# A change to a kernel

A Trainium2 kernel in Tile. Each change is traced through the code before it is run; then its result is given, and at the end why.

## The kernel

This version passes the check below.

~~~python
import math
from contextlib import ExitStack
import concourse.bass as bass
import concourse.tile as tile
from concourse import bass_isa, mybir
from concourse.masks import make_identity
from concourse._compat import with_exitstack
F32 = mybir.dt.float32
F16 = mybir.dt.float16
BF16 = mybir.dt.bfloat16
I32 = mybir.dt.int32
AF = mybir.ActivationFunctionType
ALU = mybir.AluOpType
AX = mybir.AxisListType
PSUM = bass.MemoryType.PSUM
LN_EPS = 1e-05
RMS_EPS = 1.1920929e-07
SINK_ITERS = 50
KN = dict(HP=100, SP=3, GL=2, OL=3, AB=25, PR="QOKGXFCS", EH="V", MP=0, L2="S", XL=2, SL=0, SM="V", CO=1,
          TG="k:k q:q g:g po:o pt:o p1:m p2:m p3:m lg:m l2:m y:y", TB="k:1 q:1 g:1 o:2 m:1 y:1")
QB = 11
QSCALE = float(2**QB)
LNQ = QB * math.log(2.0)
EXPMASK = 0x7F800000
@with_exitstack
def kernel_body(ctx: ExitStack, tc: tile.TileContext, x, cx, wqT, wkT, wvT, woT, bo, gvec,
                          w24T, base24, gate, wb, out):
    nc = tc.nc
    V, S, G, T, D = nc.vector, nc.scalar, nc.gpsimd, nc.tensor, nc.sync
    NB, C, N = x.shape
    P = 128
    NC = C // P
    NJ = 2
    H = N // NJ
    NA = H // P
    HID = wqT.shape[1]
    NI = HID // P
    NH = 8
    DH = HID // NH
    NO = 24
    NS = 8
    cp = ctx.enter_context(tc.tile_pool(name="cp", bufs=1))
    sp = ctx.enter_context(tc.tile_pool(name="sp", bufs=1))
    pp = ctx.enter_context(tc.tile_pool(name="pp", bufs=1, space=PSUM))
    def st(shape, dt, tag, name, bufs):
        return sp.tile(shape, dt, tag=tag, name=name, bufs=bufs)
    def pt(shape, use, name):
        tag = TG[use]
        return pp.tile(shape, F32, tag=tag, name=name, bufs=TB[tag])
    TG = dict(e.split(":") for e in KN["TG"].split())
    TB = {a: int(n) for a, n in (e.split(":") for e in KN["TB"].split())}
    S.preload_act_table_set("natural_log_exp_and_others")
    ident = cp.tile([P, P], F32, tag="ident", name="ident")
    make_identity(nc, ident)
    sel = cp.tile([2 * NO, NO], F32, tag="sel", name="sel")
    D.dma_start(out=sel[0:NO, :], in_=ident[0:NO, 0:NO])
    D.dma_start(out=sel[NO:2 * NO, :], in_=ident[0:NO, 0:NO])
    wq = cp.tile([P, NC, HID], F32, tag="wq", name="wq")
    D.dma_start(out=wq, in_=wqT.rearrange("(c p) h -> p c h", p=P))
    wv = cp.tile([P, NC, HID], F32, tag="wv", name="wv")
    wo = cp.tile([P, NI, C], F32, tag="wo", name="wo")
    wkh = cp.tile([P, NC, HID], F16, tag="wkh", name="wkh")
    wkl = cp.tile([P, NC, HID], F16, tag="wkl", name="wkl")
    wbh = cp.tile([P, 4, HID], F16, tag="wbh", name="wbh")
    wbl = cp.tile([P, 4, HID], F16, tag="wbl", name="wbl")
    w24 = cp.tile([P, N // P, 2 * NO], F16, tag="w24", name="w24")
    bo8 = cp.tile([P, C], F32, tag="bo8", name="bo8")
    g16 = cp.tile([P, NC], F32, tag="g16", name="g16")
    bas = cp.tile([P, NO], F32, tag="bas", name="bas")
    gg = cp.tile([P, 1], F32, tag="gg", name="gg")
    og = cp.tile([P, 1], F32, tag="og", name="og")
    nhalf = cp.tile([P, 4], F32, tag="nhalf", name="nhalf")
    G.memset(nhalf, -0.5)
    zero4 = cp.tile([P, NA], F32, tag="zero4", name="zero4")
    G.memset(zero4, 0.0)
    ws = {}
    def pow2_scale(amax, expo, name, clamp=(2.0**-60, 2.0**60)):
        t = cp.tile([P, 3], F32, tag=name, name=name)
        V.tensor_scalar(t[:, 0:1], amax, clamp[0], clamp[1], ALU.max, ALU.min)
        V.tensor_single_scalar(t[:, 0:1].bitcast(I32), t[:, 0:1].bitcast(I32), EXPMASK, ALU.bitwise_and)
        V.tensor_scalar(t[:, 2:3], t[:, 0:1], float(2.0**-expo), None, ALU.mult)
        V.reciprocal(t[:, 1:2], t[:, 2:3])
        return t[:, 1:2], t[:, 2:3]
    def split_weight(src, parts, hi, lo, name, free):
        am = cp.tile([P, 2], F32, tag=name + "m", name=name + "m")
        V.tensor_reduce(am[:, 0:1], src, AX.XY, ALU.max, apply_absolute_value=True)
        G.partition_all_reduce(am[:, 1:2], am[:, 0:1], P, bass_isa.ReduceOp.max)
        s, inv = pow2_scale(am[:, 1:2], 11, name + "s")
        V.tensor_scalar(hi, src, s, None, ALU.mult)
        V.scalar_tensor_tensor(lo, src, s, hi, ALU.mult, ALU.subtract)
        ws[name] = inv
    wktmp = st([P, NC, HID], F32, "e32", "wktmp", 1)
    D.dma_start(out=wktmp, in_=wkT.rearrange("(c p) h -> p c h", p=P))
    split_weight(wktmp, NC, wkh, wkl, "wk", HID)
    def load_rest():
        D.dma_start(out=wv, in_=wvT.rearrange("(c p) h -> p c h", p=P))
        D.dma_start(out=wo, in_=woT.rearrange("(i p) o -> p i o", p=P))
        S.dma_start(out=bo8, in_=bo)
        S.dma_start(out=g16, in_=gvec.rearrange("(c p) -> p c", p=P))
        S.dma_start(out=bas, in_=base24)
        S.dma_start(out=gg, in_=gate)
        V.tensor_single_scalar(bo8, bo8, 0.125, ALU.mult)
        V.tensor_single_scalar(g16, g16, math.sqrt(C), ALU.mult)
        e = cp.tile([P, 4], F32, tag="sg", name="sg")
        V.tensor_scalar(e[:, 0:1], gg, -1.0, 80.0, ALU.mult, ALU.min)
        S.activation(e[:, 1:2], e[:, 0:1], AF.Exp)
        V.tensor_single_scalar(e[:, 2:3], e[:, 1:2], 1.0, ALU.add)
        V.reciprocal(gg, e[:, 2:3])
        V.tensor_mul(og, gg, e[:, 1:2])
        wbt = st([P, 2, HID], F32, "q32", "wbt0", 2)
        wbt2 = st([P, 2, HID], F32, "q32", "wbt1", 2)
        wr = wb.rearrange("(k p) h -> p k h", p=P)
        am = cp.tile([P, 4], F32, tag="wbm", name="wbm")
        for q, t in enumerate((wbt, wbt2)):
            D.dma_start(out=t, in_=wr[:, 2 * q:2 * q + 2, :])
            V.tensor_reduce(am[:, q:q + 1], t, AX.XY, ALU.max, apply_absolute_value=True)
        V.tensor_max(am[:, 2:3], am[:, 0:1], am[:, 1:2])
        G.partition_all_reduce(am[:, 3:4], am[:, 2:3], P, bass_isa.ReduceOp.max)
        s, inv = pow2_scale(am[:, 3:4], 11, "wbs")
        ws["wb"] = inv
        for q, t in enumerate((wbt, wbt2)):
            hi, lo = wbh[:, 2 * q:2 * q + 2, :], wbl[:, 2 * q:2 * q + 2, :]
            V.tensor_scalar(hi, t, s, None, ALU.mult)
            V.scalar_tensor_tensor(lo, t, s, hi, ALU.mult, ALU.subtract)
        wt = st([P, N // P, NO], F32, "q32", "w24t", 2)
        D.dma_start(out=wt, in_=w24T.rearrange("(a p) m -> p a m", p=P))
        split_weight(wt, N // P, w24[:, :, 0:NO], w24[:, :, NO:2 * NO], "w24", NO)
    cdiag = []
    for q in range(2):
        t = cp.tile([P, P], F32, tag=f"cdiag{q}", name=f"cdiag{q}")
        G.memset(t, 0.0)
        cdiag.append(t)
    B = [dict() for _ in range(NB)]
    def ctx_load(b, j):
        t = st([P, NC, H], F32, "c32", f"c32_{b}_{j}", 1)
        D.dma_start(out=t, in_=cx[b, :, j * H:(j + 1) * H].rearrange("(c p) n -> p c n", p=P))
        B[b][("c32", j)] = t
    def ctx_prep(b, j):
        t = B[b].pop(("c32", j))
        sm = st([P, 12], F32, "csm", f"csm_{b}_{j}", 4)
        ch = st([P, NC, 2, H], F16, "ch", f"ch_{b}_{j}", 2)
        S.activation(ch[:, :, 0, :], t, AF.Square, accum_out=sm[:, 0:1])
        G.partition_all_reduce(sm[:, 1:2], sm[:, 0:1], P, bass_isa.ReduceOp.add)
        V.tensor_scalar(sm[:, 2:3], sm[:, 1:2], 2.0**-60, 2.0**100, ALU.max, ALU.min)
        V.tensor_scalar(sm[:, 2:3].bitcast(I32), sm[:, 2:3].bitcast(I32), 1, EXPMASK,
                        ALU.logical_shift_right, ALU.bitwise_and)
        V.tensor_scalar(sm[:, 3:4], sm[:, 2:3], float(2.0**(127 - 64 - 9 - 4)), None, ALU.mult)
        V.reciprocal(sm[:, 4:5], sm[:, 3:4])
        V.tensor_mul(sm[:, 5:6], sm[:, 3:4], ws["wk"])
        ct = st([P, 2, NA, C], F16, "ct", f"ct_{b}_{j}", 2)
        for c in range(NC):
            S.activation(ch[:, c, 0, :], t[:, c, :], AF.Copy, scale=sm[:, 4:5])
            V.scalar_tensor_tensor(ch[:, c, 1, :], t[:, c, :], sm[:, 4:5], ch[:, c, 0, :], ALU.mult, ALU.subtract)
            D.dma_start_transpose(out=ct.rearrange("p h a c -> p (h a) c")[:, :, c * P:(c + 1) * P],
                                  in_=ch[:, c].rearrange("p h n -> p (h n)"))
        B[b][("ch", j)], B[b][("ct", j)], B[b][("csm", j)] = ch, ct, sm
    def k_step(b, i, j):
        ch, sm = B[b][("ch", j)], B[b][("csm", j)]
        ps = pt([P, H], "k", f"pk_{b}_{i}_{j}")
        hs = slice(i * P, (i + 1) * P)
        for q in range(H // 512):
            ns = slice(q * 512, (q + 1) * 512)
            n = 0
            for c in range(NC):
                for w, r in ((wkh, 0), (wkh, 1), (wkl, 0)):
                    T.matmul(ps[:, ns], lhsT=w[:, c, hs], rhs=ch[:, c, r, ns], start=(n == 0), stop=(n == 5))
                    n += 1
        if j == 0:
            kb = st([P, 12], F32, "kb", f"kb_{b}_{i}", 8)
            B[b][("kb", i)] = kb
        kb = B[b][("kb", i)]
        with tc.high_priority(KN["HP"]):
            V.tensor_reduce(kb[:, 4 + j:5 + j], ps, AX.X, ALU.max, negate=True)
            V.tensor_scalar(kb[:, j:j + 1], kb[:, 4 + j:5 + j], sm[:, 5:6], LNQ, ALU.mult, ALU.add)
            e = st([P, H], F32, "e32", f"e32_{b}_{i}_{j}", 1)
            S.activation(e, ps, AF.Exp, bias=kb[:, j:j + 1], scale=sm[:, 5:6], accum_out=kb[:, 2 + j:3 + j])
        eh = st([P, 2, H], F16, "eh", f"eh_{b}_{i}_{j}", 1)
        if KN["EH"] == "X":
            S.activation(eh[:, 0, :], ps, AF.Exp, bias=kb[:, j:j + 1], scale=sm[:, 5:6])
        elif KN["EH"] == "S":
            S.copy(eh[:, 0, :], e)
        else:
            V.tensor_copy(eh[:, 0, :], e)
        G.tensor_tensor(eh[:, 1, :], e, eh[:, 0, :], ALU.subtract)
        eT = st([P, 2 * NA, P], F16, "eT", f"eT_{b}_{i}_{j}", 2)
        D.dma_start_transpose(out=eT, in_=eh.rearrange("p h n -> p (h n)"))
        B[b][("eT", i, j)] = eT
    def g_step(b, i, j):
        eT, ct = B[b].pop(("eT", i, j)), B[b][("ct", j)]
        ps = pt([P, C], "g", f"pg_{b}_{i}_{j}")
        n = 0
        for a in range(NA):
            for w, r in ((0, 0), (0, 1), (1, 0)):
                T.matmul(ps, lhsT=eT[:, w * NA + a, :], rhs=ct[:, r, a, :],
                         start=(n == 0), stop=(n == 3 * NA - 1))
                n += 1
        with tc.high_priority(KN["HP"]):
            if j == 0:
                if i == 0:
                    B[b]["p32"] = st([P, NI, C], F32, "p32", f"p32_{b}", 1)
                    B[b]["pm"] = st([P, 12], F32, "pm", f"pm_{b}", 3)
                S.copy(B[b]["p32"][:, i, :], ps)
            else:
                row_end(b, i, ps)
    def row_end(b, i, ps):
        kb = B[b].pop(("kb", i))
        p32, pm = B[b]["p32"], B[b]["pm"]
        V.tensor_tensor(kb[:, 6:7], kb[:, 0:1], kb[:, 1:2], ALU.min)
        V.tensor_scalar(kb[:, 4:6], kb[:, 0:2], kb[:, 6:7], None, ALU.subtract)
        S.activation(kb[:, 7:9], kb[:, 4:6], AF.Exp, scale=-1.0)
        V.tensor_mul(kb[:, 9:10], kb[:, 7:8], kb[:, 2:3])
        V.scalar_tensor_tensor(kb[:, 9:10], kb[:, 8:9], kb[:, 3:4], kb[:, 9:10], ALU.mult, ALU.add)
        V.reciprocal(kb[:, 10:11], kb[:, 9:10])
        V.tensor_single_scalar(kb[:, 10:11], kb[:, 10:11], 0.125, ALU.mult)
        for j in range(NJ):
            V.tensor_scalar(kb[:, j:j + 1], kb[:, 7 + j:8 + j], B[b][("csm", j)][:, 3:4], kb[:, 10:11],
                            ALU.mult, ALU.mult)
        gs = st([P, C], F32, "r1", f"gs_{b}_{i}", 2)
        V.tensor_scalar(gs, p32[:, i, :], kb[:, 0:1], None, ALU.mult)
        V.scalar_tensor_tensor(gs, ps, kb[:, 1:2], gs, ALU.mult, ALU.add)
        p1 = pt([P, 512], "p1", f"p1_{b}_{i}")
        for c in range(NC):
            T.transpose(p1[:, c * P:(c + 1) * P], gs[:, c * P:(c + 1) * P], ident)
        gt = st([P, NC, P], F32, "r1", f"gt_{b}_{i}", 2)
        S.copy(gt.rearrange("p c h -> p (c h)"), p1[:, :C])
        p2 = pt([P, 512], "p2", f"p2_{b}_{i}")
        for c in range(NC):
            T.matmul(p2[:, :P], lhsT=wv[:, c, i * P:(i + 1) * P], rhs=gt[:, c, :], start=(c == 0), stop=(c == NC - 1))
        cd = cdiag[i % 2]
        for q in range(2):
            hs = slice(q * DH, (q + 1) * DH)
            V.tensor_copy(cd[hs, hs], p2[hs, hs])
        p3 = pt([P, 512], "p3", f"p3_{b}_{i}")
        T.matmul(p3[:, :C], lhsT=cd, rhs=wo[:, i, :], start=True, stop=True)
        V.tensor_tensor(p32[:, i, :], p3[:, :C], bo8, ALU.add)
        V.tensor_reduce(pm[:, i:i + 1], p32[:, i, :], AX.X, ALU.max, apply_absolute_value=True)
        if i == NI - 1:
            V.tensor_reduce(pm[:, 4:5], pm[:, 0:4], AX.X, ALU.max)
            G.partition_all_reduce(pm[:, 5:6], pm[:, 4:5], P, bass_isa.ReduceOp.max)
            V.tensor_scalar(pm[:, 6:7], pm[:, 5:6], 2.0**-50, 2.0**60, ALU.max, ALU.min)
            V.tensor_single_scalar(pm[:, 6:7].bitcast(I32), pm[:, 6:7].bitcast(I32), EXPMASK, ALU.bitwise_and)
            V.tensor_single_scalar(pm[:, 7:8], pm[:, 6:7], float(2.0**-11), ALU.mult)
            V.reciprocal(pm[:, 8:9], pm[:, 7:8])
            V.tensor_single_scalar(pm[:, 9:10], pm[:, 8:9], 1e-12 * QSCALE, ALU.mult)
            V.tensor_mul(pm[:, 10:11], pm[:, 9:10], pm[:, 9:10])
            ph = st([P, NI, C], F16, "ph", f"ph_{b}", 1)
            pl = st([P, NI, C], F16, "pl", f"pl_{b}", 1)
            S.activation(ph, p32, AF.Copy, scale=pm[:, 8:9])
            V.scalar_tensor_tensor(pl.rearrange("p i c -> p (i c)"), p32.rearrange("p i c -> p (i c)"),
                                   pm[:, 8:9], ph.rearrange("p i c -> p (i c)"), ALU.mult, ALU.subtract)
            B[b]["ph"], B[b]["pl"] = ph, pl
    def x_load(b):
        t = st([P, NC, N], F32, "x", f"x_{b}", 4)
        for c in range(NC):
            D.dma_start(out=t[:, c, :], in_=x[b, c * P:(c + 1) * P, :])
        B[b]["x"] = t
    def ln_stats(b, t, tag):
        sm = st([P, 16], F32, tag, f"{tag}_{b}", 4)
        for c in range(NC):
            bs = st([P, N // 512, 6], F32, "bns", f"bns_{tag}_{b}_{c}", 2)
            for q in range(N // 512):
                V.bn_stats(bs[:, q, :], t[:, c, q * 512:(q + 1) * 512])
            V.bn_aggr(sm[:, 2 * c:2 * c + 2], bs.rearrange("p q s -> p (q s)"))
        mv = sm[:, 0:4].rearrange("p (c s) -> p c s", s=2)
        V.tensor_single_scalar(sm[:, 4:6].unsqueeze(2), mv[:, :, 0:1], -1.0, ALU.mult)
        V.tensor_single_scalar(sm[:, 6:8].unsqueeze(2), mv[:, :, 1:2], LN_EPS, ALU.add)
        G.tensor_tensor(sm[:, 8:10], sm[:, 6:8], nhalf[:, 0:2], ALU.pow)
        return sm
    def ln_stats2(b):
        sm = st([P, 16], F32, "ln2", f"ln2_{b}", 4)
        t = B[b]["x"]
        V.tensor_reduce(sm[:, 4:6], B[b].pop("xs"), AX.X, ALU.add)
        V.tensor_single_scalar(sm[:, 4:6], sm[:, 4:6], -1.0 / N, ALU.mult)
        mv = sm[:, 0:4].rearrange("p (c s) -> p c s", s=2)
        V.tensor_single_scalar(mv[:, :, 0:1], sm[:, 4:6].unsqueeze(2), -1.0, ALU.mult)
        for c in range(NC):
            junk = st([P, 2 * H], BF16, "fh", f"jk_{b}_{c}", 1)
            S.activation(junk, t[:, c, :], AF.Square, bias=sm[:, 4 + c:5 + c], accum_out=sm[:, 6 + c:7 + c])
        V.tensor_single_scalar(mv[:, :, 1:2], sm[:, 6:8].unsqueeze(2), 1.0 / N, ALU.mult)
        V.tensor_single_scalar(sm[:, 6:8].unsqueeze(2), mv[:, :, 1:2], LN_EPS, ALU.add)
        G.tensor_tensor(sm[:, 8:10], sm[:, 6:8], nhalf[:, 0:2], ALU.pow)
        return sm
    def x_stats(b):
        B[b]["ln1"] = ln_stats(b, B[b]["x"], "ln1")
    def xh_step(b, q):
        t, sm = B[b]["x"], B[b]["ln1"]
        xh = st([P, NC, 256], F32, "xh", f"xh_{b}_{q}", 2)
        for c in range(NC):
            G.tensor_scalar(xh[:, c, :], t[:, c, q * 256:(q + 1) * 256], sm[:, 4 + c:5 + c], sm[:, 8 + c:9 + c],
                            ALU.add, ALU.mult)
        B[b][("xh", q)] = xh
    def q_step(b, s):
        xh = B[b].pop(("xh", s))
        q32 = st([P, 2, HID], F32, "q32", f"q32_{b}_{s}", 2)
        qs = st([P, 4, 2, NH], F32, "qs", f"qs_{b}_{s}", 4)
        for t in range(2):
            off = t * P
            ps = pt([P, HID], "q", f"pq_{b}_{s}_{t}")
            for c in range(NC):
                T.matmul(ps, lhsT=xh[:, c, off:off + P], rhs=wq[:, c, :], start=(c == 0), stop=(c == NC - 1))
            with tc.high_priority(KN["HP"]):
                V.tensor_reduce(qs[:, 0, t, :], ps.rearrange("p (h d) -> p h d", d=DH), AX.X, ALU.max, negate=True)
                for h in range(NH):
                    hs = slice(h * DH, (h + 1) * DH)
                    S.activation(q32[:, t, hs], ps[:, hs], AF.Exp, bias=qs[:, 0, t, h:h + 1],
                                 accum_out=qs[:, 1, t, h:h + 1])
        V.reciprocal(qs[:, 2], qs[:, 1])
        V.tensor_single_scalar(qs[:, 3], qs[:, 2], QSCALE, ALU.mult)
        qv = q32.rearrange("p t (h d) -> p (t h) d", d=DH)
        G.tensor_tensor(qv, qv, qs[:, 3].rearrange("p t h -> p (t h)").unsqueeze(2).to_broadcast([P, 2 * NH, DH]),
                        ALU.mult)
        qh = st([P, 2, 2, HID], F16, "qh", f"qh_{b}_{s}", 1)
        V.tensor_copy(qh[:, 0], q32)
        G.tensor_tensor(qh[:, 1], q32, qh[:, 0], ALU.subtract)
        qT = st([P, 2, 2, NI, P], F16, "qT", f"qT_{b}_{s}", 2)
        D.dma_start_transpose(out=qT.rearrange("p w t i n -> p (w t i) n"), in_=qh.rearrange("p w t n -> p (w t n)"))
        B[b][("qT", s)] = qT
    def o_step(b, s):
        qT, ph, pl, pm = B[b].pop(("qT", s)), B[b]["ph"], B[b]["pl"], B[b]["pm"]
        ps = pt([P, 2, C], "po", f"po_{b}_{s}")
        for t in range(2):
            n = 0
            for i in range(NI):
                for w, r in ((0, ph), (0, pl), (1, ph)):
                    T.matmul(ps[:, t, :], lhsT=qT[:, w, t, i, :], rhs=r[:, i, :],
                             start=(n == 0), stop=(n == 3 * NI - 1))
                    n += 1
        with tc.high_priority(KN["HP"]):
            om = st([P, 6], F32, "om", f"om_{b}_{s}", 4)
            ot = st([P, 2, C], F32, "ot", f"ot_{b}_{s}", 1)
            for t in range(2):
                S.activation(ot[:, t, :], ps[:, t, :], AF.Square, accum_out=om[:, t:t + 1])
            V.tensor_scalar(om[:, 2:4], om[:, 0:2], pm[:, 10:11], None, ALU.max)
            G.tensor_tensor(om[:, 4:6], om[:, 2:4], nhalf[:, 0:2], ALU.pow)
            for t in range(2):
                S.activation(ot[:, t, :], ps[:, t, :], AF.Copy, scale=om[:, 4 + t:5 + t])
            p2 = pt([P, NC, 2, P], "pt", f"pt_{b}_{s}")
            for c in range(NC):
                for t in range(2):
                    T.transpose(p2[:, c, t, :], ot[:, t, c * P:(c + 1) * P], ident)
            xt = B[b]["x"]
            for c in range(NC):
                xs = xt[:, c, s * 256:(s + 1) * 256]
                acc = {}
                if KN["L2"] == "S":
                    if (s, c) == (0, 0):
                        B[b]["xs"] = st([P, NC, NS], F32, "xs", f"xs_{b}", 4)
                    acc = dict(accum_out=B[b]["xs"][:, c, s:s + 1])
                V.scalar_tensor_tensor(xs, p2[:, c].rearrange("p t n -> p (t n)"), g16[:, c:c + 1], xs, ALU.mult, ALU.add,
                                       **acc)
    def f_norm(b):
        sm = ln_stats2(b) if KN["L2"] == "S" else ln_stats(b, B[b]["x"], "ln2")
        B[b]["ln2"] = sm
        V.tensor_mul(sm[:, 10:12], sm[:, 6:8], sm[:, 8:10])
        V.tensor_mul(sm[:, 12:14], sm[:, 8:10], sm[:, 8:10])
        V.tensor_mul(sm[:, 12:14].unsqueeze(2), sm[:, 12:14].unsqueeze(2),
                     sm[:, 0:4].rearrange("p (c s) -> p c s", s=2)[:, :, 1:2])
        V.tensor_single_scalar(sm[:, 12:14], sm[:, 12:14], RMS_EPS, ALU.add)
        G.tensor_tensor(sm[:, 14:16], sm[:, 12:14], nhalf[:, 0:2], ALU.pow)
        V.tensor_scalar(sm[:, 14:16], sm[:, 14:16], ws["w24"], None, ALU.mult)
        B[b]["lg"] = st([P, NC, NO], F32, "lg", f"lg_{b}", 3)
    def f_logit(b, c, j):
        xt, sm = B[b]["x"], B[b]["ln2"]
        xs = xt[:, c, j * H:(j + 1) * H]
        G.tensor_scalar(xs, xs, sm[:, 4 + c:5 + c], sm[:, 8 + c:9 + c], ALU.add, ALU.mult)
        yh = st([P, 2, H], F16, "fh", f"yh_{b}_{c}_{j}", 1)
        S.copy(yh[:, 0, :], xs)
        G.tensor_tensor(yh[:, 1, :], xs, yh[:, 0, :], ALU.subtract)
        yT = st([P, 2, NA, P], F16, "fT", f"yT_{b}_{c}_{j}", 1)
        D.dma_start_transpose(out=yT.rearrange("p h a t -> p (h a) t"), in_=yh.rearrange("p h n -> p (h n)"))
        if j == 0:
            B[b][("pl", c)] = pt([P, 512], "lg", f"plg_{b}_{c}")
        ps = B[b][("pl", c)]
        pv = ps[:2 * NO, 0:2 * P].rearrange("p (h t) -> p h t", h=2)
        for a in range(NA):
            T.matmul(pv, lhsT=w24[:, j * NA + a, :], rhs=yT[:, :, a, :],
                     start=(j == 0 and a == 0), stop=(j == NJ - 1 and a == NA - 1))
        if j == NJ - 1:
            B[b].pop(("pl", c))
            with tc.high_priority(KN["HP"]):
                l = st([2 * NO, 2, P], F32, "r1", f"l48_{b}_{c}", 2)
                S.copy(l, pv)
                p2 = pt([P, 512], "l2", f"pl2_{b}_{c}")
                for w in range(2):
                    T.matmul(p2[:, :NO], lhsT=l[:, w, :], rhs=sel, start=(w == 0), stop=(w == 1))
                V.scalar_tensor_tensor(B[b]["lg"][:, c, :], p2[:, :NO], sm[:, 14 + c:15 + c], bas, ALU.mult, ALU.add)
    skz = cp.tile([P, 2 * NC, 4, 4], F32, tag="skz", name="skz")
    skw = cp.tile([P, 2 * NC, 4, 4], F32, tag="skw", name="skw")
    sku = cp.tile([P, 6, 2 * NC, 4], F32, tag="sku", name="sku")
    def bc(ap):
        return ap.unsqueeze(3).to_broadcast([P, ap.shape[1], 4, 4])
    def br(ap):
        return ap.unsqueeze(2).to_broadcast([P, ap.shape[1], 4, 4])
    def lanes(b):
        return slice((b % 2) * NC, (b % 2) * NC + NC)
    def f_soft(b):
        lg, L = B[b]["lg"], lanes(b)
        t = st([P, NC, 2, 4], F32, "s8", f"s8_{b}", 4)
        m = st([P, 3, NC, 2], F32, "s2", f"s2_{b}", 2)
        lv = lg[:, :, 16:24].rearrange("p c (q k) -> p c q k", k=4)
        V.tensor_reduce(m[:, 0], lv, AX.X, ALU.max)
        V.tensor_tensor(t, lv, m[:, 0].unsqueeze(3).to_broadcast([P, NC, 2, 4]), ALU.subtract)
        S.activation(t, t, AF.Exp)
        V.tensor_reduce(m[:, 1], t, AX.X, ALU.add)
        V.reciprocal(m[:, 2], m[:, 1])
        V.tensor_tensor(t, t, m[:, 2].unsqueeze(3).to_broadcast([P, NC, 2, 4]), ALU.mult)
        B[b]["pp"] = t
        z, w, u = skz[:, L], skw[:, L], sku[:, :, L]
        V.tensor_single_scalar(z, lg[:, :, 0:16].rearrange("p c (i j) -> p c i j", j=4), 10.0, ALU.mult)
        for p in (0, 1):
            zv = z if p == 0 else z.rearrange("p c i j -> p c j i")
            wv_ = w if p == 0 else w.rearrange("p c i j -> p c j i")
            V.tensor_reduce(u[:, 0], zv, AX.X, ALU.max, negate=True)
            V.tensor_tensor(wv_, zv, bc(u[:, 0]), ALU.add)
            S.activation(w, w, AF.Exp)
            V.tensor_reduce(u[:, 1], wv_, AX.X, ALU.add)
            S.activation(u[:, 2], u[:, 1], AF.Ln)
            V.tensor_sub(u[:, 3], u[:, 0], u[:, 2])
            V.tensor_tensor(zv, zv, bc(u[:, 3]), ALU.add)
        S.activation(w, z, AF.Exp)
    def f_absorb(b):
        L = lanes(b)
        z, w, u = skz[:, L], skw[:, L], sku[:, :, L]
        S.activation(u[:, 2:4], u[:, 4:6], AF.Ln)
        V.tensor_tensor(z, z, bc(u[:, 2]), ALU.add)
        V.tensor_tensor(z, z, br(u[:, 3]), ALU.add)
        S.activation(w, z, AF.Exp)
    def f_sink(L, lo, hi):
        w, u = skw[:, L], sku[:, :, L]
        nt = L.stop - L.start
        for it in range(lo, hi):
            for row in (True, False):
                src = w if row else w.rearrange("p c i j -> p c j i")
                if it or not row:
                    s = st([P, nt, 4, 4], F32, "sx", "sx", 2)
                    SINK_MUL.tensor_tensor(s, src, br(u[:, 5 if row else 4]), ALU.mult)
                    src = s
                V.tensor_reduce(u[:, 1], src, AX.X, ALU.add)
                V.reciprocal(u[:, 4 if row else 5], u[:, 1])
    SINK_MUL = V if KN['SM'] == 'V' else G
    def f_coef(b):
        L = lanes(b)
        z, w, u = skz[:, L], skw[:, L], sku[:, :, L]
        a = st([P, NC, 4, 4], F32, "sa", f"sa_{b}", 2)
        h = st([P, 2, NC, 4], F32, "sh", f"sh_{b}", 2)
        V.tensor_tensor(a, w, bc(u[:, 4]), ALU.mult)
        V.tensor_tensor(a, a, br(u[:, 5]), ALU.mult)
        V.tensor_scalar(a, a, gg, None, ALU.mult)
        V.tensor_scalar(h[:, 0, :, 0], B[b]["ln2"][:, 10:12], og, None, ALU.add)
        dv = a.rearrange("p c i j -> p c (i j)")[:, :, 0:16:5]
        V.tensor_tensor(dv, dv, h[:, 0, :, 0:1].to_broadcast([P, NC, 4]), ALU.add)
        V.tensor_scalar(h[:, 1], B[b]["pp"][:, :, 1, :], ws["wb"], None, ALU.mult)
        B[b]["a"], B[b]["hp"] = a, h
    def f_pre(b, c):
        xt, pv = B[b]["x"], B[b]["pp"]
        xp = st([P, HID], F32, "stg", f"xp_{b}_{c}", 2)
        S.activation(xp, xt[:, c, 0:HID], AF.Copy, scale=pv[:, c, 0, 0:1])
        for k in range(1, 4):
            V.scalar_tensor_tensor(xp, xt[:, c, k * HID:(k + 1) * HID], pv[:, c, 0, k:k + 1], xp, ALU.mult, ALU.add)
        xq = st([P, 2, HID], F16, "xq", f"xq_{b}_{c}", 1)
        V.tensor_copy(xq[:, 0, :], xp)
        V.tensor_tensor(xq[:, 1, :], xp, xq[:, 0, :], ALU.subtract)
        xT = st([P, 2, 4, P], F16, "xT", f"xT_{b}_{c}", 1)
        D.dma_start_transpose(out=xT.rearrange("p w k t -> p (w k) t"), in_=xq.rearrange("p w n -> p (w n)"))
        ps = pt([P, HID], "y", f"py_{b}_{c}")
        n = 0
        for k in range(4):
            for w, r in ((0, wbh), (0, wbl), (1, wbh)):
                T.matmul(ps, lhsT=xT[:, w, k, :], rhs=r[:, k, :], start=(n == 0), stop=(n == 11))
                n += 1
        B[b][("y", c)] = ps
    def f_mix(b, c, i):
        xt, sm, a, hp = B[b]["x"], B[b]["ln2"], B[b]["a"], B[b]["hp"]
        o = st([P, HID], F32, "stg", f"stg_{b}_{c}_{i}", 2)
        S.activation(o, xt[:, c, 0:HID], AF.Identity, scale=a[:, c, i, 0:1], bias=sm[:, 2 * c:2 * c + 1])
        V.scalar_tensor_tensor(o, B[b][("y", c)], hp[:, 1, c, i:i + 1], o, ALU.mult, ALU.add)
        for k in range(1, 4):
            E = G if k == 3 and i < KN["MP"] else V
            E.scalar_tensor_tensor(o, xt[:, c, k * HID:(k + 1) * HID], a[:, c, i, k:k + 1], o, ALU.mult, ALU.add)
        D.dma_start(out=out[b, c * P:(c + 1) * P, i * HID:(i + 1) * HID], in_=o)
    GL = KN['GL']
    Q0 = NS + GL
    OL = KN['OL']
    F0 = Q0 + NS + OL
    H1 = KN['AB']
    H2 = SINK_ITERS - 1 - H1
    PS, PC, PO, PG, PK, PX, PQ, PF = (KN['PR'].index(z) for z in 'SCOGKXQF')
    ev = []
    def at(slot, prio, fn, *a):
        ev.append((slot, prio, len(ev), fn, a))
    for b in range(NB):
        t = b * NS
        for s in range(NS):
            at(t + s, PK, k_step, b, s % 4, s // 4)
            at(t + s + GL, PG, g_step, b, s % 4, s // 4)
            at(t + Q0 + s, PQ, q_step, b, s)
            at(t + Q0 + OL + s, PO, o_step, b, s)
            at(t + Q0 + s - 1, PX, xh_step, b, s)
        for j in range(NJ):
            at(max(t + 4 * j - 5, -1), PX, ctx_load, b, j)
            at(max(t + 4 * j - 3, -1), PX, ctx_prep, b, j)
        at(t + Q0 - KN['XL'], PX, x_load, b)
        at(t + Q0 - 2, PX, x_stats, b)
        t += F0
        at(t, PS, f_norm, b)
        for k in range(4):
            at(t + k // 2, PS, f_logit, b, k // 2, k % 2)
        at(t + 1, PS, f_soft, b)
        both, mine = slice(0, 2 * NC), lanes(b)
        lead = both if b else mine
        n = KN['SP']
        w = [H2 * k // n for k in range(n + 1)]
        if b:
            at(t + 1, PS, f_absorb, b - 1)
        for k in range(n):
            at(t + 2 + k, PS, f_sink, lead, w[k], w[k + 1])
        at(t + 1 + n, PS, f_sink, mine, H2, H1)
        if b == NB - 1:
            at(t + 2 + n, PS, f_absorb, b)
            at(t + 2 + n, PS, f_sink, mine, 0, H2)
            t -= 3
        t += NS + 1 + n
        at(t, PC, f_coef, b)
        for c in range(NC):
            at(t + c, PF, f_pre, b, c)
            for i in range(4):
                at(t + c + 1, PF, f_mix, b, c, i)
    at(0, PX, load_rest)
    for _, _, _, fn, a in sorted(ev, key=lambda e: e[:3]):
        fn(*a)
def _arrange(i):
    import numpy as np
    c = np.ascontiguousarray
    P = 128
    w24 = np.concatenate([i["L0_ffn_W_res"], i["L0_ffn_W_pre"], i["L0_ffn_W_post"]], axis=0)
    base = np.concatenate([np.asarray(i["L0_ffn_H_res_base"]).reshape(-1), i["L0_ffn_H_pre_base"],
                           i["L0_ffn_H_post_base"]])
    return {
        "x": c(i["x"]), "cx": c(i["ctx_4096"]),
        "wqT": c(np.asarray(i["L0_xattn_Wq"]).T), "wkT": c(np.asarray(i["L0_xattn_Wk"]).T),
        "wvT": c(np.asarray(i["L0_xattn_Wv"]).T), "woT": c(np.asarray(i["L0_xattn_Wo"]).T),
        "bo": c(np.broadcast_to(i["L0_xattn_bo"], (P, 256))), "gvec": c(np.asarray(i["L0_xattn_g"]).reshape(-1)),
        "w24T": c(w24.T), "base24": c(np.broadcast_to(base, (P, 24))),
        "gate": c(np.broadcast_to(i["L0_ffn_gate"], (P, 1))), "wb": c(i["L0_ffn_W_branch"]),
    }
def kernel(**inputs):
    import numpy as _np
    import concourse.bacc as _bacc
    import concourse.tile as _tile
    from concourse import mybir as _mybir
    from concourse.bass_utils import run_bass_kernel_spmd as _run
    nc = _bacc.Bacc("TRN2", target_bir_lowering=False, num_devices=1)
    arrays, args = {}, []
    for name, a in _arrange({k: _np.asarray(v) for k, v in inputs.items()}).items():
        arrays[f"in_{name}_dram"] = a
        args.append(nc.dram_tensor(f"in_{name}_dram", a.shape, _mybir.dt.from_np(a.dtype), kind="ExternalInput").ap())
    o = nc.dram_tensor("out_0_dram", inputs["x"].shape, F32, kind="ExternalOutput").ap()
    with _tile.TileContext(nc, schedule_with_timeline_sim=True) as tc:
        kernel_body(tc, *args, o)
    r = _run(nc, [arrays], core_ids=[0])
    return r.results[0]["out_0_dram"]
~~~

## The check

Each version is built for the chip and then run in the instruction-level simulator with its race detector on. The run must end, and the outputs must be finite and agree with the reference within bounds. A version can fail by a data race, a semaphore race, a deadlock, NaN or inf, wrong values, a read of memory that it has not written, or a refusal by the build. The simulator fills memory that was never written with NaN and refuses most reads of bytes that still belong to an earlier tile. Tile gives a tile its slot at its first write; tiles of one tag take their slots in the order in which the code first writes them, while other ready work may be reordered; a deadlock over slots is found when the kernel is built. The race detector takes semaphore waits and drains, with what follows from them, as order. Queue order serves between TensorE's matmuls and transposes, except in the row-tile case below; on another engine it does not order a compute instruction's write after an earlier compute instruction's read, whatever the distance. It also counts as data races, when nothing orders them, two engines on one PSUM bank and 32-partition quadrant, reads included; two matmuls from different row tiles of one tiling mode into one bank and quadrant; and two Pool instructions in which different Q7 cores both read or both write the same 16 partitions, the cores being counted from each operand's start partition. A wait on an engine's compute instruction covers its earlier compute instructions. Most reads of SBUF or PSUM bytes last written under another tensor's name are refused, padding included.

## Change 1, to the kernel above

~~~diff
--- before.py
+++ after.py
@@ -16,7 +16,8 @@
 LN_EPS = 1e-05
 RMS_EPS = 1.1920929e-07
 SINK_ITERS = 50
-KN = dict(HP=100, SP=3, GL=2, OL=3, AB=25, PR="QOKGXFCS", EH="V", MP=0, L2="S", XL=2, SL=0, SM="V", CO=1,
+KN = dict(HP=100, KS=1, GL=2, QO=10, QS=1, OL=3, XA=1, CL=5, CP=3, XL=2, XS=2, FO=1, FS=0.5, SO=0, SN=3, SS=1, MO=1, MP=0, MS=1, MI=0,
+          AB=25, PR="LQOKGXFCS", EH="S", MA=0, S2=1, L2="S", SM="V", XQ="fh", XT="fT", FB=1, FT=1, QN=3,
           TG="k:k q:q g:g po:o pt:o p1:m p2:m p3:m lg:m l2:m y:y", TB="k:1 q:1 g:1 o:2 m:1 y:1")
 QB = 11
 QSCALE = float(2**QB)
@@ -71,8 +72,6 @@
     og = cp.tile([P, 1], F32, tag="og", name="og")
     nhalf = cp.tile([P, 4], F32, tag="nhalf", name="nhalf")
     G.memset(nhalf, -0.5)
-    zero4 = cp.tile([P, NA], F32, tag="zero4", name="zero4")
-    G.memset(zero4, 0.0)
     ws = {}
     def pow2_scale(amax, expo, name, clamp=(2.0**-60, 2.0**60)):
         t = cp.tile([P, 3], F32, tag=name, name=name)
@@ -107,8 +106,8 @@
         V.tensor_single_scalar(e[:, 2:3], e[:, 1:2], 1.0, ALU.add)
         V.reciprocal(gg, e[:, 2:3])
         V.tensor_mul(og, gg, e[:, 1:2])
-        wbt = st([P, 2, HID], F32, "q32", "wbt0", 2)
-        wbt2 = st([P, 2, HID], F32, "q32", "wbt1", 2)
+        wbt = st([P, 2, HID], F32, "e32", "wbt0", 1)
+        wbt2 = st([P, 2, HID], F32, "c32", "wbt1", 1)
         wr = wb.rearrange("(k p) h -> p k h", p=P)
         am = cp.tile([P, 4], F32, tag="wbm", name="wbm")
         for q, t in enumerate((wbt, wbt2)):
@@ -122,7 +121,7 @@
             hi, lo = wbh[:, 2 * q:2 * q + 2, :], wbl[:, 2 * q:2 * q + 2, :]
             V.tensor_scalar(hi, t, s, None, ALU.mult)
             V.scalar_tensor_tensor(lo, t, s, hi, ALU.mult, ALU.subtract)
-        wt = st([P, N // P, NO], F32, "q32", "w24t", 2)
+        wt = st([P, N // P, NO], F32, "e32", "w24t", 1)
         D.dma_start(out=wt, in_=w24T.rearrange("(a p) m -> p a m", p=P))
         split_weight(wt, N // P, w24[:, :, 0:NO], w24[:, :, NO:2 * NO], "w24", NO)
     cdiag = []
@@ -274,7 +273,7 @@
         mv = sm[:, 0:4].rearrange("p (c s) -> p c s", s=2)
         V.tensor_single_scalar(mv[:, :, 0:1], sm[:, 4:6].unsqueeze(2), -1.0, ALU.mult)
         for c in range(NC):
-            junk = st([P, 2 * H], BF16, "fh", f"jk_{b}_{c}", 1)
+            junk = st([P, 2 * H], BF16, "fh", f"jk_{b}_{c}", KN["FB"])
             S.activation(junk, t[:, c, :], AF.Square, bias=sm[:, 4 + c:5 + c], accum_out=sm[:, 6 + c:7 + c])
         V.tensor_single_scalar(mv[:, :, 1:2], sm[:, 6:8].unsqueeze(2), 1.0 / N, ALU.mult)
         V.tensor_single_scalar(sm[:, 6:8].unsqueeze(2), mv[:, :, 1:2], LN_EPS, ALU.add)
@@ -291,27 +290,25 @@
         B[b][("xh", q)] = xh
     def q_step(b, s):
         xh = B[b].pop(("xh", s))
-        q32 = st([P, 2, HID], F32, "q32", f"q32_{b}_{s}", 2)
-        qs = st([P, 4, 2, NH], F32, "qs", f"qs_{b}_{s}", 4)
+        qh = st([P, 2, 2, HID], F16, "qh", f"qh_{b}_{s}", 1)
         for t in range(2):
+            q32 = st([P, HID], F32, "q32", f"q32_{b}_{s}_{t}", KN["QN"])
+            qs = st([P, 4, NH], F32, "qs", f"qs_{b}_{s}_{t}", 8)
             off = t * P
             ps = pt([P, HID], "q", f"pq_{b}_{s}_{t}")
             for c in range(NC):
                 T.matmul(ps, lhsT=xh[:, c, off:off + P], rhs=wq[:, c, :], start=(c == 0), stop=(c == NC - 1))
             with tc.high_priority(KN["HP"]):
-                V.tensor_reduce(qs[:, 0, t, :], ps.rearrange("p (h d) -> p h d", d=DH), AX.X, ALU.max, negate=True)
+                V.tensor_reduce(qs[:, 0, :], ps.rearrange("p (h d) -> p h d", d=DH), AX.X, ALU.max, negate=True)
                 for h in range(NH):
                     hs = slice(h * DH, (h + 1) * DH)
-                    S.activation(q32[:, t, hs], ps[:, hs], AF.Exp, bias=qs[:, 0, t, h:h + 1],
-                                 accum_out=qs[:, 1, t, h:h + 1])
-        V.reciprocal(qs[:, 2], qs[:, 1])
-        V.tensor_single_scalar(qs[:, 3], qs[:, 2], QSCALE, ALU.mult)
-        qv = q32.rearrange("p t (h d) -> p (t h) d", d=DH)
-        G.tensor_tensor(qv, qv, qs[:, 3].rearrange("p t h -> p (t h)").unsqueeze(2).to_broadcast([P, 2 * NH, DH]),
-                        ALU.mult)
-        qh = st([P, 2, 2, HID], F16, "qh", f"qh_{b}_{s}", 1)
-        V.tensor_copy(qh[:, 0], q32)
-        G.tensor_tensor(qh[:, 1], q32, qh[:, 0], ALU.subtract)
+                    S.activation(q32[:, hs], ps[:, hs], AF.Exp, bias=qs[:, 0, h:h + 1], accum_out=qs[:, 1, h:h + 1])
+            V.reciprocal(qs[:, 2], qs[:, 1])
+            V.tensor_single_scalar(qs[:, 3], qs[:, 2], QSCALE, ALU.mult)
+            qv = q32.rearrange("p (h d) -> p h d", d=DH)
+            G.tensor_tensor(qv, qv, qs[:, 3].unsqueeze(2).to_broadcast([P, NH, DH]), ALU.mult)
+            V.tensor_copy(qh[:, 0, t, :], q32)
+            G.tensor_tensor(qh[:, 1, t, :], q32, qh[:, 0, t, :], ALU.subtract)
         qT = st([P, 2, 2, NI, P], F16, "qT", f"qT_{b}_{s}", 2)
         D.dma_start_transpose(out=qT.rearrange("p w t i n -> p (w t i) n"), in_=qh.rearrange("p w t n -> p (w t n)"))
         B[b][("qT", s)] = qT
@@ -358,15 +355,15 @@
         V.tensor_single_scalar(sm[:, 12:14], sm[:, 12:14], RMS_EPS, ALU.add)
         G.tensor_tensor(sm[:, 14:16], sm[:, 12:14], nhalf[:, 0:2], ALU.pow)
         V.tensor_scalar(sm[:, 14:16], sm[:, 14:16], ws["w24"], None, ALU.mult)
-        B[b]["lg"] = st([P, NC, NO], F32, "lg", f"lg_{b}", 3)
+        B[b]["lg"] = st([P, NC, NO], F32, "lg", f"lg_{b}", 2)
     def f_logit(b, c, j):
         xt, sm = B[b]["x"], B[b]["ln2"]
         xs = xt[:, c, j * H:(j + 1) * H]
         G.tensor_scalar(xs, xs, sm[:, 4 + c:5 + c], sm[:, 8 + c:9 + c], ALU.add, ALU.mult)
-        yh = st([P, 2, H], F16, "fh", f"yh_{b}_{c}_{j}", 1)
+        yh = st([P, 2, H], F16, "fh", f"yh_{b}_{c}_{j}", KN["FB"])
         S.copy(yh[:, 0, :], xs)
         G.tensor_tensor(yh[:, 1, :], xs, yh[:, 0, :], ALU.subtract)
-        yT = st([P, 2, NA, P], F16, "fT", f"yT_{b}_{c}_{j}", 1)
+        yT = st([P, 2, NA, P], F16, "fT", f"yT_{b}_{c}_{j}", KN["FT"])
         D.dma_start_transpose(out=yT.rearrange("p h a t -> p (h a) t"), in_=yh.rearrange("p h n -> p (h n)"))
         if j == 0:
             B[b][("pl", c)] = pt([P, 512], "lg", f"plg_{b}_{c}")
@@ -457,10 +454,10 @@
         S.activation(xp, xt[:, c, 0:HID], AF.Copy, scale=pv[:, c, 0, 0:1])
         for k in range(1, 4):
             V.scalar_tensor_tensor(xp, xt[:, c, k * HID:(k + 1) * HID], pv[:, c, 0, k:k + 1], xp, ALU.mult, ALU.add)
-        xq = st([P, 2, HID], F16, "xq", f"xq_{b}_{c}", 1)
+        xq = st([P, 2, HID], F16, KN["XQ"], f"xq_{b}_{c}", KN["FB"])
         V.tensor_copy(xq[:, 0, :], xp)
         V.tensor_tensor(xq[:, 1, :], xp, xq[:, 0, :], ALU.subtract)
-        xT = st([P, 2, 4, P], F16, "xT", f"xT_{b}_{c}", 1)
+        xT = st([P, 2, 4, P], F16, KN["XT"], f"xT_{b}_{c}", KN["FT"])
         D.dma_start_transpose(out=xT.rearrange("p w k t -> p (w k) t"), in_=xq.rearrange("p w n -> p (w n)"))
         ps = pt([P, HID], "y", f"py_{b}_{c}")
         n = 0
@@ -472,59 +469,66 @@
     def f_mix(b, c, i):
         xt, sm, a, hp = B[b]["x"], B[b]["ln2"], B[b]["a"], B[b]["hp"]
         o = st([P, HID], F32, "stg", f"stg_{b}_{c}_{i}", 2)
-        S.activation(o, xt[:, c, 0:HID], AF.Identity, scale=a[:, c, i, 0:1], bias=sm[:, 2 * c:2 * c + 1])
+        xv = xt[:, c, :].rearrange("p (k n) -> p k n", k=4)
+        S.activation(o, xv[:, 0], AF.Identity, scale=a[:, c, i, 0:1], bias=sm[:, 2 * c:2 * c + 1])
         V.scalar_tensor_tensor(o, B[b][("y", c)], hp[:, 1, c, i:i + 1], o, ALU.mult, ALU.add)
-        for k in range(1, 4):
-            E = G if k == 3 and i < KN["MP"] else V
-            E.scalar_tensor_tensor(o, xt[:, c, k * HID:(k + 1) * HID], a[:, c, i, k:k + 1], o, ALU.mult, ALU.add)
+        if i < KN["MA"]:
+            o2 = st([P, HID], F32, "stg2", f"stg2_{b}_{c}_{i}", KN["S2"])
+            S.activation(o2, xv[:, 1], AF.Copy, scale=a[:, c, i, 1:2])
+            for k in (2, 3):
+                V.scalar_tensor_tensor(o2, xv[:, k], a[:, c, i, k:k + 1], o2, ALU.mult, ALU.add)
+            G.tensor_tensor(o, o, o2, ALU.add)
+        else:
+            for k in range(1, 4):
+                V.scalar_tensor_tensor(o, xv[:, k], a[:, c, i, k:k + 1], o, ALU.mult, ALU.add)
         D.dma_start(out=out[b, c * P:(c + 1) * P, i * HID:(i + 1) * HID], in_=o)
-    GL = KN['GL']
-    Q0 = NS + GL
-    OL = KN['OL']
-    F0 = Q0 + NS + OL
-    H1 = KN['AB']
+    K = KN
+    H1 = K["AB"]
     H2 = SINK_ITERS - 1 - H1
-    PS, PC, PO, PG, PK, PX, PQ, PF = (KN['PR'].index(z) for z in 'SCOGKXQF')
+    PS, PL, PC, PO, PG, PK, PX, PQ, PF = (K["PR"].index(z) for z in "SLCOGKXQF")
     ev = []
     def at(slot, prio, fn, *a):
         ev.append((slot, prio, len(ev), fn, a))
     for b in range(NB):
         t = b * NS
+        q0 = t + K["QO"]
         for s in range(NS):
-            at(t + s, PK, k_step, b, s % 4, s // 4)
-            at(t + s + GL, PG, g_step, b, s % 4, s // 4)
-            at(t + Q0 + s, PQ, q_step, b, s)
-            at(t + Q0 + OL + s, PO, o_step, b, s)
-            at(t + Q0 + s - 1, PX, xh_step, b, s)
+            at(t + s * K["KS"], PK, k_step, b, s % 4, s // 4)
+            at(t + s * K["KS"] + K["GL"], PG, g_step, b, s % 4, s // 4)
+            at(q0 + s * K["QS"], PQ, q_step, b, s)
+            at(q0 + s * K["QS"] + K["OL"], PO, o_step, b, s)
+            at(q0 + s * K["QS"] - K["XA"], PX, xh_step, b, s)
         for j in range(NJ):
-            at(max(t + 4 * j - 5, -1), PX, ctx_load, b, j)
-            at(max(t + 4 * j - 3, -1), PX, ctx_prep, b, j)
-        at(t + Q0 - KN['XL'], PX, x_load, b)
-        at(t + Q0 - 2, PX, x_stats, b)
-        t += F0
-        at(t, PS, f_norm, b)
+            at(max(t + 4 * j - K["CL"], -1), PX, ctx_load, b, j)
+            at(max(t + 4 * j - K["CP"], -1), PX, ctx_prep, b, j)
+        at(q0 - K["XL"], PX, x_load, b)
+        at(q0 - K["XS"], PX, x_stats, b)
+        f0 = q0 + (NS - 1) * K["QS"] + K["OL"] + K["FO"]
+        at(f0, PL, f_norm, b)
         for k in range(4):
-            at(t + k // 2, PS, f_logit, b, k // 2, k % 2)
-        at(t + 1, PS, f_soft, b)
+            at(f0 + k * K["FS"], PL, f_logit, b, k // 2, k % 2)
+        s0 = f0 + 3 * K["FS"] + K["SO"]
+        at(s0, PS, f_soft, b)
         both, mine = slice(0, 2 * NC), lanes(b)
         lead = both if b else mine
-        n = KN['SP']
+        n = K["SN"]
         w = [H2 * k // n for k in range(n + 1)]
         if b:
-            at(t + 1, PS, f_absorb, b - 1)
+            at(s0, PS, f_absorb, b - 1)
         for k in range(n):
-            at(t + 2 + k, PS, f_sink, lead, w[k], w[k + 1])
-        at(t + 1 + n, PS, f_sink, mine, H2, H1)
+            at(s0 + k * K["SS"], PS, f_sink, lead, w[k], w[k + 1])
+        s1 = s0 + n * K["SS"]
+        at(s1, PS, f_sink, mine, H2, H1)
+        m0 = s1 + K["MO"] + NS
         if b == NB - 1:
-            at(t + 2 + n, PS, f_absorb, b)
-            at(t + 2 + n, PS, f_sink, mine, 0, H2)
-            t -= 3
-        t += NS + 1 + n
-        at(t, PC, f_coef, b)
-        for c in range(NC):
-            at(t + c, PF, f_pre, b, c)
+            at(s1, PS, f_absorb, b)
+            at(s1, PS, f_sink, mine, 0, H2)
+            m0 = s1 + 1
+        at(m0 - 0.01, PC, f_coef, b)
+        for c in range(NC):
+            at(m0 - K["MP"] + c * K["MS"], PF, f_pre, b, c)
             for i in range(4):
-                at(t + c + 1, PF, f_mix, b, c, i)
+                at(m0 + c * K["MS"] + i * K["MI"], PF, f_mix, b, c, i)
     at(0, PX, load_rest)
     for _, _, _, fn, a in sorted(ev, key=lambda e: e[:3]):
         fn(*a)
~~~

### Trace

1. The diff in order:
   - KN gets new knobs, with PR="LQOKGXFCS", EH="S", XQ="fh", XT="fT", FS=0.5 and QN=3. TG and TB are unchanged.
   - `zero4` goes.
   - `wbt`, `wbt2` and `wt` move from tag q32 to e32, c32 and e32, one slot each.
   - `junk`, `yh` and `yT` keep one slot through FB and FT.
   - `q_step` uses one q32 and one qs tile per half, with qh taken before the loop.
   - lg goes from 3 slots to 2.
   - xq and xT join tags fh and fT.
   - `f_mix` gains an o2 branch and the view xv.
   - The event table gains fractional slots and a priority L of its own.

2. `zero4`: no printed line reads it after its memset. Closed.

3. Does moving wbt2 to c32 stall start-up?
   - Slot -1 runs ctx_load(0,0), ctx_prep(0,0) and ctx_load(0,1), since 4-5 = -1. ctx_prep(0,1) runs at slot 1. load_rest runs at slot 0 after k_step(0,0,0), because K precedes X.
   - The first write of wbt2 therefore needs c32_0_1 released, and its readers come later in the code, in ctx_prep(0,1). That prep needs ch slot 2 of 2, ct slot 2 of 2, csm and ws["wk"], and nothing in e32, c32 or load_rest.
   - The e32 chain is e32_0_0_0, wbt0, w24t, e32_0_1_0. It waits for wbt2 and so for the prep, and the prep does not wait for that chain.
   - Ready work may be reordered, so this is delay and no cycle.

4. `q_step`: each half writes all 512 columns of q32 through eight activations of 64.
   - `qs[:, 0, :]` is [P,8], as is the reduce of [P,8,64]. Row 1 is filled by the accumulators, and rows 2 and 3 by V, before G reads row 3.
   - qh's first write is now the copy for t=0, and all four [w,t] blocks are written before the transpose DMA. The GpSimd operands are all SBUF.
   - Legal, and fully written.

5. Tags fh and fT, one slot each: junk is 4096 B, yh 4096 B, and xq 2·512·2 = 2048 B. xT has the transposed shape of xq.
   - Within f_pre, xq is written, read by the DMA and finished. Within each f_logit, yh and yT finish before the next fh tile.
   - No fh tile stays open across events.

6. EH="S" takes `S.copy(eh[:, 0, :], e)`, an SBUF fp32 read to fp16. `f_mix` with MA=0 takes the else branch, and xv[:, k] names the same columns as the old slice. Closed.

7. Event slots for batch b: q0 = 8b+10 and f0 = 8b+10+7+3+1 = 8b+21. The f_logit calls have k*0.5 added: (c0,j0) at 8b+21, (c0,j1) at 8b+21.5, (c1,j0) at 8b+22, (c1,j1) at 8b+22.5.
   - s0 = 8b+22.5, where L sorts before S, so f_soft follows the last logit.
   - s1 = 8b+25.5, m0 = 8b+34.5, f_coef at 8b+34.49.
   - Absorb(b) is at 8b+30.5, with sinks until 8b+33.5, and f_soft(b+2), on the same lanes, is at 8b+38.5. Lanes do not clash.
   - x_load(b+4) at 8b+40 follows the last mix at 8b+35.5, so four x slots serve. lg_b is last read at 8b+22.5, and two slots serve.

8. What now sits between the two halves of a logit pair? The first half does `B[b][("pl", c)] = pt([P, 512], "lg", ...)`, tag m, TB m:1. Its matmul with start=True takes the only m slot. The tile stays live until `S.copy(l, pv)` in the j=1 half.
   - Formerly both halves had the same slot and priority with adjacent indices, so nothing could intervene. Now 0.5 slot lies between them, and everything of priority Q, O, K, G, X and on at the integer slot is traced in that gap.

9. Which gap events use tag m? Only row_end (p1, p2, p3), from g_step with j=1, s=4..7, at slots 8b'+6 to 8b'+9.
   - Gap after 8b+21: the residue mod 8 is 5, and j=1 g_steps have residues 6, 7, 0, 1. None.
   - Gap after 8b+22: the residue is 6, so s=4 of b' = b+2. For b=0, slot 22 runs f_logit(0,1,0) with L=0 first, then g_step(2,0,1) with row_end(2,0), and at 22.5 f_logit(0,1,1). This needs NB ≥ 3. NB comes from x.shape and is not printed. Four x slots and the pipelining of batches suggest more than two.

10. Can row_end(2,0) simply wait while f_logit(0,1,1) runs ahead? Tag m in code order is plg_0_1, p1_2_0, p2, p3, pl2_0_1. The first transpose into p1 waits for plg_0_1's release, and so for `S.copy(l, pv)`.
    - That copy is the first write of l48_0_1: `l = st([2 * NO, 2, P], F32, "r1", ..., 2)`. Tag r1 in code order is gs_2_0, gt_2_0, l48_0_1, since row_end is traced first.
    - gs_2_0 can be written, because it needs only SBUF operands and the g bank. gt_2_0's first write is `S.copy(gt..., p1[:, :C])`, which needs the transposes into p1.

11. The ring: p1_2_0 waits for plg_0_1's slot. plg_0_1's release waits for the write of l48_0_1. l48_0_1, third in tag r1, waits for its turn behind gt_2_0. gt_2_0 reads p1_2_0.
    - Could l48 take a free r1 slot early? Tiles of one tag are first written in code order, so gt_2_0 comes first. Could high_priority reorder them? Both stand inside such blocks, and priority does not change the order within a tag.
    - The ring does not open on any schedule.

12. Remaining places: PSUM stays at k 2 banks + q 1 + g 1 + o 2 + m 1 + y 1 = 8. In the y tag, py_b_0 is read by four mixes at m0 before f_pre(b,1) at m0+1. stg tiles are short-lived. No further fault appears.

13. Weighing: the start-up reuse in step 3 resolves. The split logit pair around row_end closes a ring through tags m and r1, met while the kernel is built, before any simulated access. The only doubt is the unprinted NB, should it be below 3. The forecast is a slot deadlock found by the build.

Verdict before the run: it deadlocks (chance of passing: 5 in 100).

### Result

The version deadlocked.

~~~text
DeadlockException: Deadlock detected!
Tile x_4_6365 (needed by I-6366, InstDMACopy from kernel.py::254) is waiting for a slot of tag 'x' of pool 'sp' (bufs=4); all of that tag's slots are held by x_0_670, x_1_1699, x_2_3167, x_3_4711.
Tile p1_2_0_2663 (needed by I-2664, InstMatmult from kernel.py::222) is waiting for a slot of tag 'm' of pool 'pp' (bufs=1); all of that tag's slots are held by plg_0_1_2514.
Tile ct_3_1_3429 (needed by I-3432, InstDmaTransposeAnt from kernel.py::153) is waiting for a slot of tag 'ct' of pool 'sp' (bufs=2); all of that tag's slots are held by ct_2_1_1897, ct_3_0_2481.
Tile pg_2_2_1_3113 (needed by I-3114, InstMatmult from kernel.py::193) is waiting for a slot of tag 'g' of pool 'pp' (bufs=1); all of that tag's slots are held by pg_2_1_1_2889.
Tile c32_4_1_4487 (needed by I-4488, InstDMACopy from kernel.py::135) is waiting for a slot of tag 'c32' of pool 'sp' (bufs=1); all of that tag's slots are held by c32_4_0_3712.
Tile eT_3_0_0_3111 (needed by I-3112, InstDmaTransposeAnt from kernel.py::185) is waiting for a slot of tag 'eT' of pool 'sp' (bufs=2); all of that tag's slots are held by eT_2_2_1_2624, eT_2_3_1_2887.
Tile ch_4_0_4013 (needed by I-4014, InstActivation from kernel.py::141) is waiting for a slot of tag 'ch' of pool 'sp' (bufs=2); all of that tag's slots are held by ch_3_0_2473, ch_3_1_3421.
Tile eh_3_1_0_3349 (needed by I-3350, InstTensorCopy from kernel.py::180) is waiting for a slot of tag 'eh' of pool 'sp' (bufs=1); all of that tag's slots are held by eh_3_0_0_3108.
Tile e32_3_2_0_3541 (needed by I-3542, InstActivation from kernel.py::175) is waiting for a slot of tag 'e32' of pool 'sp' (bufs=1); all of that tag's slots are held by e32_3_1_0_3347.
Tile pk_3_3_0_3660 (needed by I-3661, InstMatmult from kernel.py::165) is waiting for a slot of tag 'k' of pool 'pp' (bufs=1); all of that tag's slots are held by pk_3_2_0_3525.
[cut]
~~~

## Trying a fix

Steps 8 to 11 found this fault. The message's p1_2_0, waiting for tag m (bufs=1) held by plg_0_1, is step 11's ring. The x_4 line settles step 9's doubt about NB. A repair can trace both halves of a logit pair without row_end between them.

~~~diff
--- before.py
+++ after.py
@@ -507,5 +507,5 @@
         at(f0, PL, f_norm, b)
         for k in range(4):
-            at(f0 + k * K["FS"], PL, f_logit, b, k // 2, k % 2)
+            at(f0 + k // 2 * 2 * K["FS"], PL, f_logit, b, k // 2, k % 2)
         s0 = f0 + 3 * K["FS"] + K["SO"]
         at(s0, PS, f_soft, b)
~~~

Both halves of a pair now share a slot, 8b+21 or 8b+22, and priority L with adjacent indices, so plg, l48 and pl2 precede p1_2_0 and gs_2_0 in tags m and r1. f_soft stays at 8b+22.5, after both pairs. No tile or byte is added. The inversions left, in eT, qT, ph and pl, were in the passing kernel; wbt2 behind c32_0_1 only delays. A hidden race elsewhere is the remaining risk. Chance of passing: 88 in 100.

The patched version passed the check.

The passing run confirms that tracing both halves of a pair together removes the deadlock; it does not test the r1 link apart, and the patched version was not run on a chip. The patch cures the fault for the check. It gives up the half-slot gap inside each pair, while f_soft stays at 8b+22.5. A tag of its own for l48 is another place to cut the ring, at the cost of space, and is untested.

## Why change 1 failed

The check's rule decides it: tiles of one tag are first written in code order. A tile that stays open across two events is therefore safe only if its release needs nothing that waits for its slot. Before the change both halves of a pair had the same slot and priority with adjacent indices, so no `row_end` could be traced between the tile's first write and `S.copy(l, pv)`.

On a chip. The build stops while the instructions are being ordered, so no program exists and nothing reaches a chip.

The trace in hindsight. Steps 8 to 11 decided it, and they hold. The doubt over NB is settled: the message names a fifth batch's x tile, so step 9's need for three batches is met. The message shows the wait on tag m; the link through r1 rests on the code. One number is false. Step 7 has "sinks until 8b+33.5" for batch b, but its last sinks run with the lead lanes of batch b+1 at 8b+32.5; 8b+33.5 belongs to batch b+1's own lanes alone. For the last batch, absorb and the final sinks stand at 8b+25.5 and the mixes start at 8b+26.5, which step 7 leaves out. The conclusion on lanes stands.

To carry over. When a schedule change puts a gap between two events that share one open tile, list which events fall in the gap and take a slot of its tag, and count the slots. If one of them must wait for the open tile's slot, check whether the release needs anything that waits for that event, such as a later tile of another tag that it also uses.
